# A change to a kernel

A Trainium2 kernel in Tile. Each change is traced through the code before it is run; then its result is given, and at the end why.

## The inputs

From the reference program:

~~~python
kernel_name = 'mk_perceiver_d2_seqx_r4_699a8a'
~~~

The reference program's inputs, by name, type and shape:

~~~text
x: float32 [16, 64, 256]
ctx_1024: float32 [16, 1024, 256]
fside_BxS2_0: float32 [16, 1024]
mask_BxS2_bf0: bool [16, 1024]
mask_BxS2_bk0: bool [16, 1024]
L0_xattn_Wq: float32 [256, 256]
L0_xattn_bq: float32 [256]
L0_xattn_Wkv: float32 [256, 512]
L0_xattn_bkv: float32 [512]
L0_xattn_Wout: float32 [256, 256]
L0_xattn_bout: float32 [256]
L0_attn_Wq: float32 [256, 256]
L0_attn_bq: float32 [256]
L0_attn_Wk: float32 [256, 256]
L0_attn_bk: float32 [256]
L0_attn_Wv: float32 [256, 256]
L0_attn_bv: float32 [256]
L0_ffn_w_router: float32 [256, 8]
L0_ffn_w1: float32 [8, 256, 1024]
L0_ffn_w2: float32 [8, 1024, 256]
L0_ffn_bias: float32 [1, 1, 256]
L1_xattn_Wq_w: float32 [256, 256]
L1_xattn_Wq_b: float32 [256]
L1_xattn_Wkv_w: float32 [512, 256]
L1_xattn_Wkv_b: float32 [512]
L1_xattn_out_w: float32 [256, 256]
L1_xattn_out_b: float32 [256]
L1_attn_w_qkv: float32 [256, 768]
L1_attn_w_proj: float32 [256, 256]
L1_attn_b_proj: float32 [256]
L1_ffn_w_gate: float32 [704, 256]
L1_ffn_w_up: float32 [704, 256]
L1_ffn_w_down: float32 [256, 704]
~~~

## The kernel

This version passes the check below. Parts that the changes do not touch are left out, as marked.

~~~python
from contextlib import ExitStack, contextmanager
import numpy as np
import concourse.bass as bass
import concourse.tile as tile
from concourse import mybir
from concourse._compat import with_exitstack
F32 = mybir.dt.float32
I32 = mybir.dt.int32
U32 = mybir.dt.uint32
U8 = mybir.dt.uint8
AF = mybir.ActivationFunctionType
ALU = mybir.AluOpType
AX = mybir.AxisListType
PSUM = bass.MemoryType.PSUM
DRAM = bass.MemoryType.DRAM
P = 128
B, SQ, SK, D = 16, 64, 1024, 256
H, HD = 16, 16
T = B * SQ
NT = T // P
KC = D // P
E, CAP, FF = 8, 256, 1024
NI = 704
BLK = 16
EPS = 1e-5
BIG = 1e30
_CONSTS = {}
_n = 0
for _name, _w in (
# ... lines 30 to 37 stand in the diff
    ("sin0", 16),
    ("cos1", 64),
    ("sin1", 64),
    ("parq", 2),
    ("iota8", 8),
# ... lines 43 to 48 stand in the diff
    _n += _w
NCONST = _n
COLB = ("L0_xattn_bq", "L0_xattn_bk", "L0_xattn_bv", "L0_attn_bq", "L0_attn_bk", "L1_xattn_bq", "L1_xattn_bk", "L1_xattn_bv")
ROWB = ("L0_xattn_bout", "L0_attn_bv", "L0_ffn_bias", "L1_xattn_out_b", "L1_attn_b_proj")
def _constants():
    c = np.zeros((P, NCONST), np.float32)
    def put(name, value):
        a, b = _CONSTS[name]
        c[:, a:b] = value
    p = np.arange(P)
# ... lines 59 to 67 stand in the diff
        if m % HD < HD // 2:
            r0[m + HD // 2, m] = -1.0
        else:
            r0[m - HD // 2, m] = 1.0
        if m % 2 == 0:
            r1[m + 1, m] = -1.0
        else:
# ... lines 75 to 78 left out
    with np.errstate(over="ignore"):
# ... lines 80 to 85 left out
    a1 = (np.arange(SQ, dtype=f32)[:, None] * theta1[None, :])[:, (p % HD) // 2].T
    put("cos1", np.cos(a1))
    put("sin1", np.sin(a1))
    par = np.stack([(p // HD) % 2 == j for j in range(2)], 1).astype(np.float32)
    put("parq", -(HD ** -0.5) * par)
    put("iota8", np.arange(E) - E)
    n = np.arange(NT)
# ... lines 93 to 98 stand in the diff
def kernel_body(ctx: ExitStack, tc: tile.TileContext, a: dict, out: bass.AP):
    nc = tc.nc
    cpool = ctx.enter_context(tc.tile_pool(name="cpool", bufs=1))
    xpool = ctx.enter_context(tc.tile_pool(name="xpool", bufs=1))
    small = ctx.enter_context(tc.tile_pool(name="small", bufs=3))
    dram = ctx.enter_context(tc.tile_pool(name="dram", bufs=1, space=DRAM))
    psum = {}
    @contextmanager
    def banks(s, t, o, m):
        with ExitStack() as st:
            for name, n in (("s", s), ("t", t), ("o", o), ("m", m)):
                psum[name] = st.enter_context(tc.tile_pool(name=f"ps_{name}", bufs=n, space=PSUM))
            yield
    consts = cpool.tile([P, NCONST], F32, name="consts")
    nc.gpsimd.dma_start(consts, a["consts"])
    def const(name):
        lo, hi = _CONSTS[name]
        return consts[:, lo:hi]
    ident = const("ident")
    eps = const("eps")
    xf = a["x"].rearrange("b s d -> (b s) d")
    of = out.rearrange("b s d -> (b s) d")
    x = [xpool.tile([P, D], F32, name=f"x_{n}") for n in range(NT)]
    colb = cpool.tile([P, KC * len(COLB)], F32, name="colb")
    rowb = cpool.tile([P, D * len(ROWB)], F32, name="rowb")
    def colbias(name, dt):
        j = KC * COLB.index(name) + dt
        return colb[:, j : j + 1]
# ... lines 127 to 145 stand in the diff
    wqkv = weight("L1_attn_w_qkv", 3 * D, nc.scalar)
    wproj = weight("L1_attn_w_proj", D, nc.scalar)
    turn = [0]
    def evacuate(dst, src, vector=None):
        turn[0] += 1
        if turn[0] % 2 if vector is None else vector:
            nc.vector.tensor_copy(dst, src)
        else:
            nc.scalar.copy(dst, src)
    def layernorm(pool):
        mv = small.tile([P, NT, 2], F32, name="mv")
        for n in range(NT):
            st = small.tile([P, 6], F32, name="bnst")
            nc.vector.bn_stats(st, x[n])
            nc.vector.bn_aggr(mv[:, n, :], st)
        sd = small.tile([P, NT], F32, name="sd")
        nc.scalar.activation(sd, mv[:, :, 1], AF.Sqrt, bias=eps)
        rstd = small.tile([P, NT], F32, name="rstd")
        nc.vector.reciprocal(rstd, sd)
        xn = pool.tile([P, NT, D], F32, name="xn")
        for n in range(NT):
            nc.vector.tensor_scalar(
# ... lines 168 to 173 stand in the diff
            pt = psum["t"].tile([P, 512], F32, name="pst")
            for c in range(KC):
                for j in range(2):
                    nc.tensor.transpose(
                        pt[:, (2 * c + j) * P : (2 * c + j + 1) * P],
                        xn[:, n + j, c * P : (c + 1) * P],
                        ident,
                    )
            if regroup:
                for c in range(KC):
                    evacuate(
                        xT[:, c, :].rearrange("p (s b) -> p b s", b=B)[:, 2 * n : 2 * n + 4, :],
                        pt[:, c * 256 : (c + 1) * 256].rearrange("p (b s) -> p b s", s=SQ),
                    )
            else:
                evacuate(xT[:, :, n * P : (n + 2) * P], pt.rearrange("p (c t) -> p c t", c=KC))
        return xT
    def project_rows(n, oT, w, bias):
        pm = psum["m"].tile([P, 512], F32, name="psm")
        for c in range(KC):
            nc.tensor.matmul(pm[:, :D], oT[:, c, :], w[:, c, :], start=(c == 0), stop=(c == KC - 1))
# ... lines 195 to 205 stand in the diff
                ctxT[b] = two.tile([P, KC, SK], F32, name="ctxT")
                nc.sync.dma_start(ctxT[b], a["ctxT"][b].rearrange("(c p) k -> p c k", p=P))
                m8 = two.tile([P, SK], U8, name="m8")
                nc.sync.dma_start(m8, a[mask][b].partition_broadcast(P))
                nb = two.tile([P, SK], F32, name="negb")
                if keep:
                    nc.gpsimd.tensor_scalar(nb, m8, -BIG, BIG, ALU.mult, ALU.add)
# ... lines 213 to 221 stand in the diff
                    kT[b] = two.tile([P, KC, SK], F32, name="kT")
                    v[b] = two.tile([P, NK, D], F32, name="v")
                pm = psum["m"].tile([P, 512], F32, name="psm")
                if step < 4:
                    dt, cols = step // 2, slice((step % 2) * 512, (step % 2 + 1) * 512)
                    for c in range(KC):
# ... lines 228 to 238 left out
                else:
                    k = 2 * (step - 4)
                    for j in range(2):
                        for c in range(KC):
                            nc.tensor.matmul(
                                pm[:, j * D : (j + 1) * D],
                                ctxT[b][:, c, (k + j) * P : (k + j + 1) * P],
                                wkv[:, c, D : 2 * D],
                                start=(c == 0),
# ... lines 248 to 280 stand in the diff
            mn, sums, es, eT, po, osb = {}, {}, {}, {}, {}, {}
            NG = 4
            def scores(b, dt, hf):
                if dt == 0 and hf == 0:
                    mn[b] = two.tile([P, 2, NP], F32, name="mn")
                    sums[b] = two.tile([P, NP], F32, name="sums")
                if hf == 0:
                    for g in range(NG):
                        es[b, dt, g] = wide.tile([P, SK], F32, name="e")
                cols = slice(hf * 512, (hf + 1) * 512)
                sc = [psum["s"].tile([P, 512], F32, name="pss") for _ in range(NG)]
                for g in range(NG):
# ... lines 293 to 299 stand in the diff
                    )
                for g in range(NG):
                    pr = dt * NG + g
                    e = es[b, dt, g]
                    nc.vector.tensor_tensor_reduce(
                        out=e[:, cols],
                        in0=sc[g],
                        in1=negb[b][:, cols],
                        scale=1.0,
# ... lines 309 to 323 left out
                eT[b, dt, k] = turned.tile([P, NG, P], F32, name="eT")
# ... lines 325 to 338 left out
            def outputs(b):
# ... lines 340 to 343 left out
                rec = two.tile([P, NP], F32, name="rec")
                nc.vector.reciprocal(rec, sums[b])
                if half == 0:
                    osb[n] = two.tile([P, NP, 2, HD], F32, name="osb")
# ... lines 348 to 361 left out
                pt = psum["t"].tile([P, 512], F32, name="pst")
                rows = osb[n].rearrange("p r j d -> p (r j d)")
                for c in range(KC):
                    nc.tensor.transpose(pt[:, c * P : (c + 1) * P], rows[:, c * P : (c + 1) * P], ident)
                oT = two.tile([P, KC, P], F32, name="oT")
                for c in range(KC):
                    nc.vector.tensor_scalar(
                        oT[:, c, :], pt[:, c * P : (c + 1) * P], colbias(bv, c), None, ALU.add
                    )
# ... lines 371 to 378 stand in the diff
                    vector = i % 2 == 1
                    if i + 2 < len(slots):
                        scores(*slots[i + 2])
                    for part in range(2):
                        if steps:
                            project(*steps.pop(0), vector)
                        if i < len(slots):
# ... lines 386 to 556 stand in the diff
            nc.tensor.transpose(pt[:, c * P : (c + 1) * P], oT[:, c, n * P : (n + 1) * P], ident)
        nc.vector.tensor_tensor(x[n], pt[:, :D], x[n], ALU.add)
    def rotated(pool, xT, w, b, dt, cols, rot, cos, sin, L):
        pm = psum["m"].tile([P, 512], F32, name="psm")
        for c in range(KC):
            nc.tensor.matmul(
# ... lines 563 to 569 left out
        pr = psum["m"].tile([P, 512], F32, name="psm")
        nc.tensor.matmul(pr, rot, y, start=True, stop=True)
        shape = [P, 512 // L, L]
        yc = pool.tile([P, 512], F32, name="yc")
# ... lines 574 to 579 left out
        ys = pool.tile([P, 512], F32, name="ys")
# ... lines 581 to 587 left out
    def column_attention(wq, wk, wv, bq, bk, bv, rot, cos, sin):
        with ExitStack() as st:
# ... lines 590 to 592 left out
            two = st.enter_context(tc.tile_pool(name="ca2", bufs=2, reuse_waits="tile"))
            kz = one.tile([P, KC, SQ, 2, B], F32, name="kz")
            qT = one.tile([P, KC, T], F32, name="qT")
            vz = one.tile([P, SQ // 4, H // 2, 2, HD], F32, name="vz")
            oT = one.tile([P, KC, T], F32, name="oT")
# ... lines 598 to 617 left out
            NQ = 8
            def project(dt, hf):
                cols = slice(hf * 512, (hf + 1) * 512)
                yc, ys = rotated(two, xT, wk, bk, dt, cols, rot, cos, sin, B)
                nc.vector.tensor_tensor(yc, yc, ys, ALU.add)
                y3 = yc.rearrange("p (s l) -> p s l", l=B)
                seqs = slice(hf * 32, (hf + 1) * 32)
                nc.gpsimd.tensor_scalar(kz[:, dt, seqs, 0, :], y3, const("parq")[:, 0:1], 1.0, ALU.mult, ALU.mult)
                nc.scalar.activation(kz[:, dt, seqs, 1, :], y3, AF.Copy, scale=const("parq")[:, 1:2])
                yc, ys = rotated(two, xT, wq, bq, dt, cols, rot, cos, sin, B)
                nc.vector.tensor_tensor(qT[:, dt, cols], yc, ys, ALU.add)
# ... lines 629 to 651 left out
            def weights(hf):
# ... lines 653 to 668 left out
                NB = W // B
# ... lines 670 to 675 left out
                mn = two.tile([P, NB], F32, name="mn")
# ... lines 677 to 679 left out
                sums = two.tile([P, NB], F32, name="sums")
# ... lines 681 to 684 left out
                eT = two.tile([P, NG, KC, NQ, B], F32, name="eT")
# ... lines 686 to 709 left out
            for hf in range(2):
                for dt in range(KC):
                    project(dt, hf)
                eT = weights(hf)
                for u in range(4 * hf, 4 * hf + 4):
                    values(u)
# ... lines 716 to 738 stand in the diff
        nc.vector.scalar_tensor_tensor(lo, hi, 2.0, lo, ALU.mult, ALU.add)
        nc.vector.scalar_tensor_tensor(
            hi.rearrange("p (g k) -> p g k", k=BLK),
            lo.rearrange("p (g k) -> p g k", k=BLK),
            0.5,
            scl.unsqueeze(2).to_broadcast(shape),
            ALU.mult,
            ALU.mult,
        )
        nc.vector.scalar_tensor_tensor(
            dst.bitcast(I32), src.bitcast(I32), -0x80000000, hi.bitcast(I32), ALU.bitwise_and, ALU.bitwise_or
        )
    def moe(between):
        with ExitStack() as st:
# ... lines 753 to 858 left out
                hT = two.tile([P, FF // P, CAP], F32, name="hT")
# ... lines 860 to 887 left out
            for n in range(NT):
                nc.gpsimd.tensor_tensor(x[n], x[n], rowbias("L0_ffn_bias"), ALU.add)
                for k in range(2):
                    g = four.tile([P, D], F32, name="g")
                    nc.gpsimd.indirect_dma_start(
# ... lines 893 to 895 left out
                        in_offset=bass.IndirectOffsetOnAxis(ap=get[:, k, n : n + 1], axis=0),
                        bounds_check=E * CAP - 1,
                        oob_is_err=False,
                    )
                    nc.vector.scalar_tensor_tensor(
                        x[n], g, wgt[k][:, n : n + 1], x[n], ALU.mult, ALU.add
# ... lines 902 to 908 stand in the diff
            xb[j * 512 : (j + 1) * 512, :].rearrange("(p r) d -> p (r d)", p=P), zero
        )
    ew = {}
    ewpool = []
    def load_expert(e):
        w1 = ewpool[0].tile([P, KC, FF], F32, name="w1")
        nc.sync.dma_start(w1, a["L0_ffn_w1"][e].rearrange("(c p) f -> p c f", p=P))
        w2 = ewpool[0].tile([P, FF // P, D], F32, name="w2")
        nc.sync.dma_start(w2, a["L0_ffn_w2"][e].rearrange("(f p) d -> p f d", p=P))
        ew[e] = (w1, w2)
    RG = 8
    PG = NI // RG
    NCH = (NI + P - 1) // P
    wgT = cpool.tile([P, KC, NI], F32, name="wgT")
    wuT = cpool.tile([P, KC, NI], F32, name="wuT")
    wdT = cpool.tile([P, NCH, D], F32, name="wdT")
    def quantize_weights(step, pool):
# ... lines 926 to 945 left out
        elif step < 6:
# ... lines 947 to 951 left out
            for g in range(0, NCH, 3):
                pt = psum["t"].tile([P, 512], F32, name="pst")
                for j in range(3):
                    w = min(P, NI - (g + j) * P)
                    nc.tensor.transpose(
                        pt[:w, j * P : (j + 1) * P], q[:, (g + j) * P : (g + j) * P + w], ident
                    )
# ... lines 959 to 1048 stand in the diff
        return v.reshape(KC, P).T
    bias = {
        "L0_xattn_bq": i["L0_xattn_bq"],
        "L0_xattn_bk": i["L0_xattn_bkv"][:D],
        "L0_xattn_bv": i["L0_xattn_bkv"][D:],
        "L0_attn_bq": i["L0_attn_bq"],
        "L0_attn_bk": i["L0_attn_bk"],
# ... lines 1056 to 1093 left out
~~~

## The check

Each version is built for the chip and then run in the instruction-level simulator with its race detector on. The run must end, and the outputs must be finite and agree with the reference within bounds. A version can fail by a data race, a semaphore race, a deadlock, NaN or inf, wrong values, a read of memory that it has not written, or a refusal by the build. The simulator fills memory that was never written with NaN and refuses most reads of bytes that still belong to an earlier tile. Tile gives a tile its slot at its first write; tiles of one tag take their slots in the order in which the code first writes them, while other ready work may be reordered; a deadlock over slots is found when the kernel is built. The race detector takes semaphore waits and drains, with what follows from them, as order. Queue order serves between TensorE's matmuls and transposes, except in the row-tile case below; on another engine it does not order a compute instruction's write after an earlier compute instruction's read, whatever the distance. It also counts as data races, when nothing orders them, two engines on one PSUM bank and 32-partition quadrant, reads included; two matmuls from different row tiles of one tiling mode into one bank and quadrant; and two Pool instructions in which different Q7 cores both read or both write the same 16 partitions, the cores being counted from each operand's start partition. A wait on an engine's compute instruction covers its earlier compute instructions. Most reads of SBUF or PSUM bytes last written under another tensor's name are refused, padding included.

## Change 1, to the kernel above

~~~diff
--- before.py
+++ after.py
@@ -30,8 +30,6 @@
     ("ident", 128),
     ("tri", 128),
     ("ones", 128),
-    ("mask0", 128),
-    ("mask1", 128),
     ("rot0", 128),
     ("rot1", 128),
     ("cos0", 16),
@@ -43,6 +41,7 @@
     ("oob", 16),
     ("par", 2),
     ("maskc", 16),
+    ("onz", 48),
     ("eps", 1),
 ):
     _CONSTS[_name] = (_n, _n + _w)
@@ -59,9 +58,6 @@
     put("ident", np.eye(P))
     put("tri", p[:, None] < p[None, :])
     put("ones", 1.0)
-    same = p[:, None] // 16 == p[None, :] // 16
-    put("mask0", np.where(same & (p[None, :] <= p[:, None]), 0.0, BIG))
-    put("mask1", np.where(p[:, None] // 64 == p[None, :] // 64, 0.0, BIG))
     r0 = np.zeros((P, P))
     r1 = np.zeros((P, P))
     for m in range(P):
@@ -93,6 +89,7 @@
     put("oob", np.stack([4096 + 2 * (n[None, :] * P + p[:, None]) + k for k in range(2)], 1).reshape(P, 16))
     put("par", par)
     put("maskc", np.where(np.arange(B)[None, :] <= p[:, None] % B, 0.0, BIG))
+    put("onz", np.repeat([1.0, 0.0, 1.0], HD))
     put("eps", EPS)
     return c
 @with_exitstack
@@ -127,19 +124,21 @@
     def rowbias(name):
         j = D * ROWB.index(name)
         return rowb[:, j : j + D]
-    def weight(name, cols, eng):
-        w = cpool.tile([P, KC, cols], F32, name=f"w_{name}")
+    first_layer = ExitStack()
+    wpool = first_layer.enter_context(tc.tile_pool(name="wpool", bufs=1))
+    def weight(name, cols, eng, pool=cpool):
+        w = pool.tile([P, KC, cols], F32, name=f"w_{name}")
         eng.dma_start(w, a[name].rearrange("(c p) n -> p c n", p=P))
         return w
-    w0kv = weight("L0_xattn_Wkv", 2 * D, nc.scalar)
+    w0kv = weight("L0_xattn_Wkv", 2 * D, nc.scalar, wpool)
     nc.scalar.dma_start(colb, a["colb"])
     for n in range(NT):
         nc.scalar.dma_start(x[n], xf[n * P : (n + 1) * P, :])
-    w0q = weight("L0_xattn_Wq", D, nc.scalar)
-    w0o = weight("L0_xattn_Wout", D, nc.scalar)
+    w0q = weight("L0_xattn_Wq", D, nc.scalar, wpool)
+    w0o = weight("L0_xattn_Wout", D, nc.scalar, wpool)
     nc.scalar.dma_start(rowb, a["rowb"].partition_broadcast(P))
-    wa = [weight(f"L0_attn_{s}", D, nc.scalar) for s in ("Wq", "Wk", "Wv")]
-    wr = weight("L0_ffn_w_router", E, nc.scalar)
+    wa = [weight(f"L0_attn_{s}", D, nc.scalar, wpool) for s in ("Wq", "Wk", "Wv")]
+    wr = weight("L0_ffn_w_router", E, nc.scalar, wpool)
     w1q = weight("L1_xattn_Wq_w", D, nc.scalar)
     w1kv = weight("L1_xattn_Wkv_w", 2 * D, nc.scalar)
     w1o = weight("L1_xattn_out_w", D, nc.scalar)
@@ -168,6 +167,29 @@
                 xn[:, n, :], x[n], mv[:, n, 0:1], rstd[:, n : n + 1], ALU.subtract, ALU.mult
             )
         return xn
+    def layernorm_rows(pool, n):
+        st = small.tile([P, 6], F32, name="bnst")
+        nc.vector.bn_stats(st, x[n])
+        mv = small.tile([P, 2], F32, name="mvr")
+        nc.vector.bn_aggr(mv, st)
+        va = small.tile([P, 1], F32, name="var")
+        nc.vector.tensor_scalar(va, mv[:, 1:2], EPS, None, ALU.add)
+        r = small.tile([P, 1], F32, name="rsd")
+        nc.gpsimd.tensor_scalar(r, mv[:, 1:2], EPS, -0.5, ALU.add, ALU.pow)
+        t = small.tile([P, 1], F32, name="nwt")
+        nc.vector.tensor_scalar(t, r, va, r, ALU.mult, ALU.mult)
+        nc.vector.tensor_scalar(t, t, -0.5, 1.5, ALU.mult, ALU.add)
+        nc.vector.tensor_tensor(r, r, t, ALU.mult)
+        xn = pool.tile([P, D], F32, name="xnr")
+        nc.vector.tensor_scalar(xn, x[n], mv[:, 0:1], r, ALU.subtract, ALU.mult)
+        return xn
+    def transposed_rows(pool, xn, vector=None):
+        pt = psum["t"].tile([P, 512], F32, name="pst")
+        for c in range(KC):
+            nc.tensor.transpose(pt[:, c * P : (c + 1) * P], xn[:, c * P : (c + 1) * P], ident)
+        xT = pool.tile([P, KC, P], F32, name="xTr")
+        evacuate(xT, pt[:, : 2 * P].rearrange("p (c t) -> p c t", c=KC), vector)
+        return xT
     def transposed(pool, xn, name, regroup=False):
         xT = pool.tile([P, KC, T], F32, name=name)
         for n in range(0, NT, 2):
@@ -195,11 +217,10 @@
         t = small.tile([P, D], F32, name="prow")
         nc.vector.tensor_tensor(t, pm[:, :D], bias, ALU.add)
         nc.gpsimd.tensor_tensor(x[n], x[n], t, ALU.add)
-    def cross_attention(layer, wq, wkv, wo, bq, bk, bv, bo, mask, keep, bias):
+    def cross_attention(layer, wq, wkv, wo, bq, bk, bv, bo, mask, keep, bias, after):
         with ExitStack() as st:
-            one = st.enter_context(tc.tile_pool(name=f"xa1_{layer}", bufs=1))
             two = st.enter_context(tc.tile_pool(name=f"xa2_{layer}", bufs=2))
-            ctxT, negb, kT, v = {}, {}, {}, {}
+            ctxT, negb, kT, v, qm = {}, {}, {}, {}, {}
             NP = H // 2
             NK = SK // P
             def load(b):
@@ -213,9 +234,11 @@
                 else:
                     nc.gpsimd.tensor_scalar(nb, m8, BIG, 0.0, ALU.mult, ALU.add)
                 if bias is not None:
-                    ab = one.tile([P, SK], F32, name="ab")
-                    nc.sync.dma_start(ab, a[bias][b].partition_broadcast(P))
-                    nc.gpsimd.tensor_tensor(nb, nb, ab, ALU.subtract)
+                    for h in range(2):
+                        cols = slice(h * 512, (h + 1) * 512)
+                        ab = two.tile([P, 512], F32, name="ab")
+                        nc.sync.dma_start(ab, a[bias][b, cols].partition_broadcast(P))
+                        nc.gpsimd.tensor_tensor(nb[:, cols], nb[:, cols], ab, ALU.subtract)
                 negb[b] = nb
             def project(b, step, vector=None):
                 if step == 0:
@@ -248,33 +271,32 @@
                                 stop=(c == KC - 1),
                             )
                     evacuate(v[b][:, k : k + 2, :], pm.rearrange("p (k d) -> p k d", k=2), vector)
-            load(0)
-            for step in range(NP):
-                project(0, step)
-            load(1)
-            qm = one.tile([P, KC, B, 2, SQ], F32, name="qm")
-            with tc.tile_pool(name=f"xa0_{layer}", bufs=1) as first:
-                xT = transposed(first, layernorm(first), "xT")
+            def queries(n):
+                xn = layernorm_rows(two, n)
+                yield
+                xT = transposed_rows(two, xn)
+                yield
+                pm = psum["m"].tile([P, 512], F32, name="psm")
                 for dt in range(KC):
-                    for hf in range(2):
-                        pm = psum["m"].tile([P, 512], F32, name="psm")
-                        for c in range(KC):
-                            nc.tensor.matmul(
-                                pm,
-                                wq[:, c, dt * P : (dt + 1) * P],
-                                xT[:, c, hf * 512 : (hf + 1) * 512],
-                                start=(c == 0),
-                                stop=(c == KC - 1),
-                            )
-                        for j in range(2):
-                            nc.vector.tensor_scalar(
-                                qm[:, dt, hf * 8 : (hf + 1) * 8, j, :],
-                                pm.rearrange("p (b q) -> p b q", q=SQ),
-                                colbias(bq, dt),
-                                const("parq")[:, j : j + 1],
-                                ALU.add,
-                                ALU.mult,
-                            )
+                    for c in range(KC):
+                        nc.tensor.matmul(
+                            pm[:, dt * P : (dt + 1) * P],
+                            wq[:, c, dt * P : (dt + 1) * P],
+                            xT[:, c, :],
+                            start=(c == 0),
+                            stop=(c == KC - 1),
+                        )
+                qm[n] = two.tile([P, KC, 2, 2, SQ], F32, name="qm")
+                for dt in range(KC):
+                    for j in range(2):
+                        nc.vector.tensor_scalar(
+                            qm[n][:, dt, :, j, :],
+                            pm[:, dt * P : (dt + 1) * P].rearrange("p (b q) -> p b q", q=SQ),
+                            colbias(bq, dt),
+                            const("parq")[:, j : j + 1],
+                            ALU.add,
+                            ALU.mult,
+                        )
             wide = st.enter_context(tc.tile_pool(name=f"xa3_{layer}", bufs=8))
             turned = st.enter_context(tc.tile_pool(name=f"xa4_{layer}", bufs=8))
             slots = [(b, dt, hf) for b in range(B) for dt in range(KC) for hf in range(2)]
@@ -293,7 +315,7 @@
                     r = 32 * g
                     nc.tensor.matmul(
                         sc[g],
-                        qm[r : r + 32, dt, b, :, :].rearrange("p j q -> p (j q)"),
+                        qm[b // 2][r : r + 32, dt, b % 2, :, :].rearrange("p j q -> p (j q)"),
                         kT[b][r : r + 32, dt, cols],
                         start=True,
                         stop=True,
@@ -371,8 +393,22 @@
                 yield
                 project_rows(n, oT, wo, rowbias(bo))
             steps = [(b, step) for b in range(B) for step in range(NP)][NP:]
-            ending = []
+            chains = []
+            def advance():
+                for o in list(chains):
+                    if next(o, o) is o:
+                        chains.remove(o)
+            def end(b):
+                yield from outputs(b)
+                if b % 2 == 1:
+                    yield from after(b // 2, two)
+            load(0)
             with tc.manual_schedule(engines={mybir.EngineType.PE}):
+                chains.append(queries(0))
+                for step in range(NP):
+                    project(0, step)
+                    advance()
+                load(1)
                 scores(*slots[0])
                 scores(*slots[1])
                 for i in range(len(slots) + 1):
@@ -386,171 +422,21 @@
                             b, dt, hf = slots[i]
                             for k in (4 * hf + 2 * part, 4 * hf + 2 * part + 1):
                                 transpose_keys(b, dt, k, vector)
-                    for o in list(ending):
-                        if next(o, o) is o:
-                            ending.remove(o)
+                    advance()
                     if i > 0:
                         b, dt, hf = slots[i - 1]
                         for k in range(4 * hf, 4 * hf + 4):
                             attend(b, dt, k)
                         if dt == KC - 1 and hf == 1:
-                            ending.append(outputs(b))
-                            next(ending[-1])
+                            chains.append(end(b))
+                            next(chains[-1])
                     if i % 4 == 0 and i // 4 + 2 < B:
                         load(i // 4 + 2)
-                while ending:
-                    for o in list(ending):
-                        if next(o, o) is o:
-                            ending.remove(o)
-    def self_attention(layer, regroup, wq, wk, wv, bq, bk, bv, rot, cos, sin, L, mask, extra, finish):
-        with ExitStack() as st:
-            one = st.enter_context(tc.tile_pool(name=f"sa1_{layer}", bufs=1))
-            two = st.enter_context(tc.tile_pool(name=f"sa2_{layer}", bufs=2))
-            wide = st.enter_context(tc.tile_pool(name=f"sa3_{layer}", bufs=3))
-            xn = layernorm(one)
-            xT = transposed(one, xn, "xT", regroup)
-            qm = one.tile([P, KC, 2, T], F32, name="qm")
-            kT = one.tile([P, KC, T], F32, name="kT")
-            for w, b, is_q in ((wq, bq, True), (wk, bk, False)):
-                for dt in range(KC):
-                    for hf in range(2):
-                        cols = slice(hf * 512, (hf + 1) * 512)
-                        pm = psum["m"].tile([P, 512], F32, name="psm")
-                        for c in range(KC):
-                            nc.tensor.matmul(
-                                pm, w[:, c, dt * P : (dt + 1) * P], xT[:, c, cols], start=(c == 0), stop=(c == KC - 1)
-                            )
-                        y = two.tile([P, 512], F32, name="y")
-                        if b is None:
-                            nc.scalar.copy(y, pm)
-                        else:
-                            nc.scalar.activation(y, pm, AF.Identity, bias=colbias(b, dt))
-                        pr = psum["m"].tile([P, 512], F32, name="psm")
-                        nc.tensor.matmul(pr, rot, y, start=True, stop=True)
-                        shape = [P, 512 // L, L]
-                        yc = two.tile([P, 512], F32, name="yc")
-                        nc.gpsimd.tensor_tensor(
-                            yc.rearrange("p (s l) -> p s l", l=L),
-                            y.rearrange("p (s l) -> p s l", l=L),
-                            cos.unsqueeze(1).to_broadcast(shape),
-                            ALU.mult,
-                        )
-                        ys = two.tile([P, 512], F32, name="ys")
-                        nc.vector.tensor_tensor(
-                            ys.rearrange("p (s l) -> p s l", l=L),
-                            pr.rearrange("p (s l) -> p s l", l=L),
-                            sin.unsqueeze(1).to_broadcast(shape),
-                            ALU.mult,
-                        )
-                        if is_q:
-                            yq = two.tile([P, 512], F32, name="yq")
-                            nc.vector.tensor_tensor(yq, yc, ys, ALU.add)
-                            for j in range(2):
-                                nc.gpsimd.tensor_scalar(
-                                    qm[:, dt, j, cols], yq, const("parq")[:, j : j + 1], 1.0, ALU.mult, ALU.mult
-                                )
-                        else:
-                            nc.vector.tensor_tensor(kT[:, dt, cols], yc, ys, ALU.add)
-            v = one.tile([P, NT, D], F32, name="v")
-            for n in range(0, NT, 2):
-                pm = psum["m"].tile([P, 512], F32, name="psm")
-                for j in range(2):
-                    for c in range(KC):
-                        nc.tensor.matmul(
-                            pm[:, j * D : (j + 1) * D],
-                            xT[:, c, (n + j) * P : (n + j + 1) * P],
-                            wv[:, c, :],
-                            start=(c == 0),
-                            stop=(c == KC - 1),
-                        )
-                if bv is None:
-                    evacuate(v[:, n : n + 2, :], pm.rearrange("p (k d) -> p k d", k=2))
-                else:
-                    nc.vector.tensor_tensor(
-                        v[:, n : n + 2, :],
-                        pm.rearrange("p (k d) -> p k d", k=2),
-                        bv.unsqueeze(1).to_broadcast([P, 2, D]),
-                        ALU.add,
-                    )
-            for n in range(NT):
-                tok = slice(n * P, (n + 1) * P)
-                po = psum["o"].tile([P, D], F32, name="pso")
-                mn = two.tile([P, H], F32, name="mn")
-                sums = two.tile([P, H], F32, name="sums")
-                for r in range(4):
-                    heads = [dt * 8 + r * 2 + j for dt in range(KC) for j in range(2)]
-                    sc = psum["s"].tile([P, 512], F32, name="pss")
-                    e = wide.tile([P, 512], F32, name="e")
-                    for i, h in enumerate(heads):
-                        nc.tensor.matmul(
-                            sc[:, i * P : (i + 1) * P],
-                            qm[32 * r : 32 * r + 32, h // 8, h % 2, tok],
-                            kT[32 * r : 32 * r + 32, h // 8, tok],
-                            start=True,
-                            stop=True,
-                        )
-                    for i, h in enumerate(heads):
-                        cols = slice(i * P, (i + 1) * P)
-                        nc.vector.tensor_tensor_reduce(
-                            out=e[:, cols],
-                            in0=sc[:, cols],
-                            in1=mask,
-                            scale=1.0,
-                            scalar=3e38,
-                            op0=ALU.add,
-                            op1=ALU.min,
-                            accum_out=mn[:, h : h + 1],
-                        )
-                        nc.scalar.activation(
-                            e[:, cols],
-                            e[:, cols],
-                            AF.Exp,
-                            scale=-1.0,
-                            bias=mn[:, h : h + 1],
-                            accum_out=sums[:, h : h + 1],
-                        )
-                    pt = psum["t"].tile([P, 512], F32, name="pst")
-                    for i in range(4):
-                        nc.tensor.transpose(pt[:, i * P : (i + 1) * P], e[:, i * P : (i + 1) * P], ident)
-                    eT = wide.tile([P, 4, P], F32, name="eT")
-                    evacuate(eT, pt.rearrange("p (k q) -> p k q", k=4))
-                    for i, h in enumerate(heads):
-                        nc.tensor.matmul(
-                            po[:, h * HD : (h + 1) * HD],
-                            eT[:, i, :],
-                            v[:, n, h * HD : (h + 1) * HD],
-                            start=True,
-                            stop=True,
-                        )
-                rec = two.tile([P, H], F32, name="rec")
-                if extra:
-                    nc.vector.tensor_scalar(sums, sums, 1.0, None, ALU.add)
-                nc.vector.reciprocal(rec, sums)
-                osb = two.tile([P, D], F32, name="osb")
-                nc.vector.tensor_tensor(
-                    osb.rearrange("p (h d) -> p h d", d=HD),
-                    po.rearrange("p (h d) -> p h d", d=HD),
-                    rec.unsqueeze(2).to_broadcast([P, H, HD]),
-                    ALU.mult,
-                )
-                pt = psum["t"].tile([P, 512], F32, name="pst")
-                for c in range(KC):
-                    nc.tensor.transpose(pt[:, c * P : (c + 1) * P], osb[:, c * P : (c + 1) * P], ident)
-                if n == 0:
-                    oT = one.tile([P, KC, T], F32, name="oT")
-                for c in range(KC):
-                    if regroup:
-                        evacuate(
-                            oT[:, c, :].rearrange("p (b s) -> p s b", s=SQ)[:, n * 8 : (n + 1) * 8, :],
-                            pt[:, c * P : (c + 1) * P].rearrange("p (s b) -> p s b", b=B),
-                        )
-                    else:
-                        evacuate(oT[:, c, tok], pt[:, c * P : (c + 1) * P])
-                if not regroup:
-                    finish(n, oT)
-            if regroup:
-                for n in range(NT):
-                    finish(n, oT)
+                    if i % 8 == 0 and i // 8 + 1 < NT:
+                        chains.append(queries(i // 8 + 1))
+                        next(chains[-1])
+                while chains:
+                    advance()
     def finish_rows(n, oT):
         pt = psum["t"].tile([P, 512], F32, name="pst")
         for c in range(KC):
@@ -716,23 +602,24 @@
                 attend(hf, eT)
             for n in range(NT):
                 finish_rows(n, oT)
-    def fp4(pool, dst, src, rows, n, tag):
+    def fp4(pool, dst, src, rows, n, tag, most=None):
         nb = n // BLK
+        most = most or n
         shape = [rows, nb, BLK]
-        av = pool.tile([P, n], F32, name=f"av{tag}")[:rows]
+        av = pool.tile([P, most], F32, name=f"av{tag}")[:rows, :n]
         a3 = av.rearrange("p (g k) -> p g k", k=BLK)
         nc.scalar.activation(av, src, AF.Abs)
-        scl = pool.tile([P, nb], F32, name=f"scl{tag}")[:rows]
+        scl = pool.tile([P, most // BLK], F32, name=f"scl{tag}")[:rows, :nb]
         nc.vector.tensor_reduce(scl, a3, AX.X, ALU.max)
         nc.vector.tensor_scalar(scl, scl, 1.0 / 6.0, 1e-12, ALU.mult, ALU.max)
-        rsc = pool.tile([P, nb], F32, name=f"rsc{tag}")[:rows]
+        rsc = pool.tile([P, most // BLK], F32, name=f"rsc{tag}")[:rows, :nb]
         nc.vector.reciprocal(rsc, scl)
         nc.vector.tensor_tensor(a3, a3, rsc.unsqueeze(2).to_broadcast(shape), ALU.mult)
-        hi = pool.tile([P, n], F32, name=f"hi{tag}")[:rows]
+        hi = pool.tile([P, most], F32, name=f"hi{tag}")[:rows, :n]
         nc.vector.tensor_scalar(hi, av, 5.0, 2.0, ALU.is_gt, ALU.mult)
         nc.vector.scalar_tensor_tensor(hi, av, 3.5, hi, ALU.is_gt, ALU.add)
         nc.vector.scalar_tensor_tensor(hi, av, 2.5, hi, ALU.is_gt, ALU.add)
-        lo = pool.tile([P, n], F32, name=f"lo{tag}")[:rows]
+        lo = pool.tile([P, most], F32, name=f"lo{tag}")[:rows, :n]
         nc.vector.tensor_scalar(lo, av, 1.75, None, ALU.is_gt)
         for mid in (1.25, 0.75, 0.25):
             nc.vector.scalar_tensor_tensor(lo, av, mid, lo, ALU.is_gt, ALU.add)
@@ -902,7 +789,7 @@
                     )
     xb = dram.tile([E * CAP, D], F32, name="xb")
     yb = dram.tile([E * CAP, D], F32, name="yb")
-    zero = cpool.tile([P, 4 * D], F32, name="zero")
+    zero = wpool.tile([P, 4 * D], F32, name="zero")
     nc.gpsimd.memset(zero, 0.0)
     for j in range(4):
         nc.gpsimd.dma_start(
@@ -959,90 +846,221 @@
                 for j in range(3):
                     w = min(P, NI - (g + j) * P)
                     evacuate(wdT[:w, g + j, t * P : (t + 1) * P], pt[:w, j * P : (j + 1) * P])
-    def feed_forward():
-        with ExitStack() as st:
-            one = st.enter_context(tc.tile_pool(name="ff1", bufs=1))
-            two = st.enter_context(tc.tile_pool(name="ff2", bufs=2))
-            NH = NI // 2
-            xn = layernorm(one)
-            xq = one.tile([P, NT, D], F32, name="xq")
-            for n in range(0, NT, 2):
-                fp4(
-                    two,
-                    xq[:, n : n + 2, :].rearrange("p n d -> p (n d)"),
-                    xn[:, n : n + 2, :].rearrange("p n d -> p (n d)"),
-                    P,
-                    2 * D,
-                    "x",
+    def last_layers(one):
+        NG = 4
+        wq, wk, wv = (wqkv[:, :, i * D : (i + 1) * D] for i in range(3))
+        rot, cos, sin = const("rot1"), const("cos1"), const("sin1")
+        onz = const("onz")
+        vzs = [one.tile([P, H // 2, 3, HD], F32, name=f"vz{i}") for i in range(2)]
+        for vz in vzs:
+            nc.gpsimd.memset(vz, 0.0)
+        NH = NI // 2
+        def row_attention(n, two):
+            vz = vzs[n % 2]
+            xn = layernorm_rows(two, n)
+            yield
+            xT = transposed_rows(two, xn)
+            yield
+            pm = psum["m"].tile([P, 512], F32, name="psm")
+            for i, (w, dt) in enumerate((w, dt) for w in (wq, wk) for dt in range(KC)):
+                for c in range(KC):
+                    nc.tensor.matmul(
+                        pm[:, i * P : (i + 1) * P],
+                        w[:, c, dt * P : (dt + 1) * P],
+                        xT[:, c, :],
+                        start=(c == 0),
+                        stop=(c == KC - 1),
+                    )
+            yy = one.tile([P, 2, 512], F32, name="ra")
+            y, yc = yy[:, 0, :], yy[:, 1, :]
+            nc.scalar.copy(y, pm)
+            shape = [P, 8, SQ]
+            nc.gpsimd.tensor_tensor(
+                yc.rearrange("p (s l) -> p s l", l=SQ),
+                y.rearrange("p (s l) -> p s l", l=SQ),
+                cos.unsqueeze(1).to_broadcast(shape),
+                ALU.mult,
+            )
+            yield
+            pr = psum["m"].tile([P, 512], F32, name="psm")
+            nc.tensor.matmul(pr, rot, y, start=True, stop=True)
+            nc.vector.tensor_tensor(
+                y.rearrange("p (s l) -> p s l", l=SQ),
+                pr.rearrange("p (s l) -> p s l", l=SQ),
+                sin.unsqueeze(1).to_broadcast(shape),
+                ALU.mult,
+            )
+            kT = one.tile([P, KC, P], F32, name="rkT")
+            nc.vector.tensor_tensor(kT.rearrange("p c t -> p (c t)"), yc[:, 256:], y[:, 256:], ALU.add)
+            nc.vector.tensor_tensor(yc[:, :256], yc[:, :256], y[:, :256], ALU.add)
+            qm = one.tile([P, KC, 2, 2, SQ], F32, name="rqm")
+            for j in range(2):
+                nc.gpsimd.tensor_scalar(
+                    qm[:, :, :, j, :],
+                    yc[:, :256].rearrange("p (c s l) -> p c s l", c=KC, l=SQ),
+                    const("parq")[:, j : j + 1],
+                    1.0,
+                    ALU.mult,
+                    ALU.mult,
                 )
-            xT = transposed(one, xq, "xT")
-            for n in range(NT):
-                tok = slice(n * P, (n + 1) * P)
-                h = two.tile([P, NI], F32, name="h")
-                for g in range(2):
-                    cols = slice(g * NH, (g + 1) * NH)
-                    pg = psum["s"].tile([P, 512], F32, name="pss")[:, :NH]
-                    pu = psum["m"].tile([P, 512], F32, name="psm")[:, :NH]
-                    for ps, w in ((pg, wgT), (pu, wuT)):
-                        for c in range(KC):
+            yield
+            pm = psum["m"].tile([P, 512], F32, name="psm")
+            for c in range(KC):
+                nc.tensor.matmul(pm[:, :D], xT[:, c, :], wv[:, c, :], start=(c == 0), stop=(c == KC - 1))
+            pv = pm[:, :D].rearrange("p (r j d) -> p r j d", j=2, d=HD)
+            for j in range(2):
+                nc.scalar.copy(vz[:, :, 2 * j, :], pv[:, :, j, :])
+            yield
+            sc = [psum["s"].tile([P, 512], F32, name="pss") for _ in range(NG)]
+            for dt in range(KC):
+                for i in range(2):
+                    for g in range(NG):
+                        r = slice(32 * g, 32 * g + 32)
+                        o = (dt * 2 + i) * SQ
+                        nc.tensor.matmul(
+                            sc[g][:, o : o + SQ],
+                            qm[r, dt, i, :, :].rearrange("p j q -> p (j q)"),
+                            kT[r, dt, i * SQ : (i + 1) * SQ],
+                            start=True,
+                            stop=True,
+                        )
+            e = one.tile([P, NG, 4, SQ], F32, name="ra")
+            for g in range(NG):
+                s3 = sc[g][:, :256].rearrange("p (s l) -> p s l", l=SQ)
+                mn = two.tile([P, 4], F32, name="rmn")
+                nc.vector.tensor_reduce(mn, s3, AX.X, ALU.min)
+                nc.vector.tensor_tensor(
+                    e[:, g, :, :], s3, mn.unsqueeze(2).to_broadcast([P, 4, SQ]), ALU.subtract
+                )
+            e2 = e.rearrange("p g s l -> p (g s l)")
+            nc.scalar.activation(e2, e2, AF.Exp, scale=-1.0)
+            yield
+            eT = one.tile([P, KC, NG, P], F32, name="turned")
+            for dt in range(KC):
+                pt = psum["t"].tile([P, 512], F32, name="pst")
+                for g in range(NG):
+                    nc.tensor.transpose(
+                        pt[:, g * P : (g + 1) * P],
+                        e[:, g, 2 * dt : 2 * dt + 2, :].rearrange("p s l -> p (s l)"),
+                        ident,
+                    )
+                evacuate(eT[:, dt, :, :], pt.rearrange("p (g q) -> p g q", g=NG), False)
+            yield
+            po = [psum["s"].tile([P, 512], F32, name="pss") for _ in range(2)]
+            for dt in range(KC):
+                for j in range(2):
+                    for g in range(NG):
+                        for i in range(2):
+                            r = slice(i * SQ, (i + 1) * SQ)
                             nc.tensor.matmul(
-                                ps, xT[:, c, tok], w[:, c, cols], start=(c == 0), stop=(c == KC - 1)
+                                po[i][32 * g : 32 * g + 32, dt * SQ : (dt + 1) * SQ],
+                                vz[r, dt * NG + g, j : j + 2, :].rearrange("p z d -> p (z d)"),
+                                eT[r, dt, g, j * SQ : (j + 1) * SQ],
+                                start=(j == 0),
+                                stop=(j == 1),
                             )
-                    nc.scalar.activation(h[:, cols], pg, AF.Silu)
-                    nc.vector.tensor_tensor(h[:, cols], pu, h[:, cols], ALU.mult)
-                hq = two.tile([P, NI], F32, name="hq")
-                fp4(two, hq, h, P, NI, "h")
-                hT = two.tile([P, NCH, P], F32, name="hT")
-                for g in range(0, NCH, 3):
-                    pt = psum["t"].tile([P, 512], F32, name="pst")
-                    for j in range(3):
-                        w = min(P, NI - (g + j) * P)
-                        nc.tensor.transpose(
-                            pt[:w, j * P : (j + 1) * P], hq[:, (g + j) * P : (g + j) * P + w], ident
+            for j in range(2):
+                for g in range(NG):
+                    for i in range(2):
+                        r = slice(i * SQ, (i + 1) * SQ)
+                        nc.tensor.matmul(
+                            po[i][32 * g : 32 * g + 32, P : 2 * P].rearrange("p (t q) -> p t q", q=SQ),
+                            onz[r, j * HD : j * HD + 32],
+                            eT[r, :, g, j * SQ : (j + 1) * SQ],
+                            start=(j == 0),
+                            stop=(j == 1),
                         )
-                    if g + 3 < NCH:
-                        evacuate(hT[:, g : g + 3, :], pt[:, : 3 * P].rearrange("p (j t) -> p j t", j=3))
-                    else:
-                        evacuate(hT[:, g : g + 2, :], pt[:, : 2 * P].rearrange("p (j t) -> p j t", j=2))
-                        w = NI - (g + 2) * P
-                        evacuate(hT[:w, g + 2, :], pt[:w, 2 * P : 3 * P])
-                py = psum["o"].tile([P, D], F32, name="pso")
-                for j in range(NCH):
-                    w = min(P, NI - j * P)
-                    nc.tensor.matmul(
-                        py, hT[:w, j, :], wdT[:w, j, :], start=(j == 0), stop=(j == NCH - 1)
-                    )
-                y = two.tile([P, D], F32, name="yout")
-                nc.vector.tensor_tensor(y, py, x[n], ALU.add)
-                nc.sync.dma_start(of[tok, :], y)
-    with banks(4, 2, 1, 1):
-        cross_attention(
-            0, w0q, w0kv, w0o, "L0_xattn_bq", "L0_xattn_bk", "L0_xattn_bv", "L0_xattn_bout",
-            "mask_BxS2_bf0", False, None,
-        )
-    with tc.tile_pool(name="ew", bufs=2) as pool:
-        ewpool.append(pool)
-        load_expert(0)
-        load_expert(1)
+            oT = two.tile([P, KC, P], F32, name="oT")
+            for i in range(2):
+                rec = two.tile([P, P], F32, name="rrec")
+                nc.vector.reciprocal(rec, po[i][:, P : 2 * P])
+                nc.vector.tensor_tensor(
+                    oT[:, :, i * SQ : (i + 1) * SQ],
+                    po[i][:, :P].rearrange("p (t q) -> p t q", q=SQ),
+                    rec.rearrange("p (t q) -> p t q", q=SQ),
+                    ALU.mult,
+                )
+            yield
+            project_rows(n, oT, wproj, rowbias("L1_attn_b_proj"))
+            yield
+        def feed_forward(n, two):
+            tok = slice(n * P, (n + 1) * P)
+            xn = layernorm_rows(two, n)
+            xq = two.tile([P, D], F32, name="xnr")
+            fp4(one, xq, xn, P, D, "h", NI)
+            yield
+            xT = transposed_rows(two, xq)
+            yield
+            h = one.tile([P, NI], F32, name="h")
+            for g in range(2):
+                cols = slice(g * NH, (g + 1) * NH)
+                pg = psum["m"].tile([P, 512], F32, name="psm")[:, :NH]
+                pu = psum["t"].tile([P, 512], F32, name="pst")[:, :NH]
+                for ps, w in ((pg, wgT), (pu, wuT)):
+                    for c in range(KC):
+                        nc.tensor.matmul(
+                            ps, xT[:, c, :], w[:, c, cols], start=(c == 0), stop=(c == KC - 1)
+                        )
+                nc.scalar.activation(h[:, cols], pg, AF.Silu)
+                nc.vector.tensor_tensor(h[:, cols], pu, h[:, cols], ALU.mult)
+                yield
+            for g in range(2):
+                cols = slice(g * NH, (g + 1) * NH)
+                fp4(one, h[:, cols], h[:, cols], P, NH, "h", NI)
+                yield
+            hT = one.tile([P, 8, P], F32, name="turned")
+            for g in range(0, NCH, 3):
+                pt = psum["t"].tile([P, 512], F32, name="pst")
+                for j in range(3):
+                    w = min(P, NI - (g + j) * P)
+                    nc.tensor.transpose(
+                        pt[:w, j * P : (j + 1) * P], h[:, (g + j) * P : (g + j) * P + w], ident
+                    )
+                if g + 3 < NCH:
+                    evacuate(hT[:, g : g + 3, :], pt[:, : 3 * P].rearrange("p (j t) -> p j t", j=3), False)
+                else:
+                    evacuate(hT[:, g : g + 2, :], pt[:, : 2 * P].rearrange("p (j t) -> p j t", j=2), False)
+                    w = NI - (g + 2) * P
+                    evacuate(hT[:w, g + 2, :], pt[:w, 2 * P : 3 * P], False)
+            yield
+            py = psum["m"].tile([P, 512], F32, name="psm")[:, :D]
+            for j in range(NCH):
+                w = min(P, NI - j * P)
+                nc.tensor.matmul(py, hT[:w, j, :], wdT[:w, j, :], start=(j == 0), stop=(j == NCH - 1))
+            y = two.tile([P, D], F32, name="xnr")
+            nc.vector.tensor_tensor(y, py, x[n], ALU.add)
+            nc.sync.dma_start(of[tok, :], y)
+        def chain(n, two):
+            yield from row_attention(n, two)
+            yield from feed_forward(n, two)
+        return chain
+    def nothing(n, two):
+        return iter(())
+    with first_layer:
         with banks(4, 2, 1, 1):
-            column_attention(
-                *wa, "L0_attn_bq", "L0_attn_bk", rowbias("L0_attn_bv"),
-                const("rot0"), const("cos0"), const("sin0"),
+            cross_attention(
+                0, w0q, w0kv, w0o, "L0_xattn_bq", "L0_xattn_bk", "L0_xattn_bv", "L0_xattn_bout",
+                "mask_BxS2_bf0", False, None, nothing,
             )
-        with banks(3, 2, 1, 2), tc.tile_pool(name="qw", bufs=1) as qpool:
-            moe(lambda e: quantize_weights(e, qpool))
-    with banks(4, 2, 1, 1):
+        with tc.tile_pool(name="ew", bufs=2) as pool:
+            ewpool.append(pool)
+            load_expert(0)
+            load_expert(1)
+            with banks(4, 2, 1, 1):
+                column_attention(
+                    *wa, "L0_attn_bq", "L0_attn_bk", rowbias("L0_attn_bv"),
+                    const("rot0"), const("cos0"), const("sin0"),
+                )
+            with banks(3, 2, 1, 2), tc.tile_pool(name="qw", bufs=1) as qpool:
+                moe(lambda e: quantize_weights(e, qpool))
+    with (
+        banks(4, 2, 1, 1),
+        tc.tile_pool(name="ll1", bufs=1) as one,
+    ):
         cross_attention(
             1, w1q, w1kv, w1o, "L1_xattn_bq", "L1_xattn_bk", "L1_xattn_bv", "L1_xattn_out_b",
-            "mask_BxS2_bk0", True, "fside_BxS2_0",
+            "mask_BxS2_bk0", True, "fside_BxS2_0", last_layers(one),
         )
-    with banks(3, 2, 1, 2):
-        self_attention(
-            1, False, wqkv[:, :, :D], wqkv[:, :, D : 2 * D], wqkv[:, :, 2 * D :], None, None, None,
-            const("rot1"), const("cos1"), const("sin1"), SQ, const("mask1"), False,
-            lambda n, oT: project_rows(n, oT[:, :, n * P : (n + 1) * P], wproj, rowbias("L1_attn_b_proj")),
-        )
-        feed_forward()
 def _layout(inputs):
     i = {k: np.asarray(v) for k, v in inputs.items()}
     def col(v):
~~~

### Trace

1. Hunks in order.
 - Constants: mask0 and mask1 go, `onz` (48 columns) arrives, so every later column offset shifts through `_CONSTS`.
 - Layer-0 weights and `zero` move from `cpool` to a new `wpool`, closed by `with first_layer:`.
 - New `layernorm_rows` (tags bnst, mvr, var, rsd, nwt, xnr) and `transposed_rows` (bank t, tag xTr).
 - `cross_attention`: `ab` is halved, `qm` becomes per row tile (two buffers), and `queries`, `end` and `advance` interleave as chains under PE manual order.
 - `self_attention` goes. `fp4` gains `most`.
 - `last_layers`: `row_attention` and `feed_forward` per row tile, with pool `ll1` (bufs=1) and PSUM tags s, t, m.

2. Constants. `put("onz", np.repeat([1.0, 0.0, 1.0], HD))` fills 48 columns. j=0 takes columns 0:32 (ones, zeros) and j=1 takes 16:48 (zeros, ones). The printed users of mask1 went with `self_attention`. No printed line reads mask0.

3. `wpool`. Its tiles are w0kv, w0q, w0o, wa, wr and zero. All printed uses precede the end of `with first_layer`. It was opened after cpool, xpool, small and dram, and the pools opened inside close before it. Later tiles over those bytes are written before read: `vzs` by memset, the rest by their producers.

4. `layernorm_rows`. r = (var+eps)^-0.5 on Pool, then t = r·va·r, t = 1.5-0.5t, r = r·t, one Newton step. The pointer scalars are all fp32. Would Pool refuse `ALU.pow`? The Trainium skill does not say. The operands are SBUF [P,1] from partition 0, so nothing printed makes it illegal.

5. Query timing. `queries(0)` has three segments inside the eight opening `advance()` calls, so qm[0] exists before `scores(*slots[0])`. queries(n) starts at i=8(n-1) and ends at 8n-6; scores for b=2n are issued at i=8n-2. The last start is i=48, n=7. qm(n+2) is written at i=8n+10, and qm(n)'s last reader was at 8n+5, so two slots suffice. The index `qm[b // 2][..., b % 2]` matches `rearrange("p (b q)")`.

6. Chains in one iteration. The odd-b chain starts every 8 iterations. Counting from its layernorm, segments are: 1 norm, 2 xT, 3 q and k, 4 rotation, 5 v, 6 scores, 7 eT, 8 po, 9 projection, 10 norm and fp4, 11 xT, 12-13 h, 14-15 fp4, 16 hT, 17 output. Row tile n at segment t stands beside n+1 at t-8, and n runs first in the list.

7. Tag "turned", one slot: can it lock? At t=15 eT(n+1) is written. At t=16 hT(n) needs the slot while eT(n+1)'s readers, the po matmuls of segment 8, come later in the code. PE does hT(n)'s transposes into two t tiles (bufs=2), which need no hT slot, then proceeds to segment 8 of n+1. Those matmuls need two s banks, which `tensor_tensor_reduce` frees independently. Their end releases eT(n+1), and ACT evacuates. Chains between them in the list (queries, the even b) are finished by then. The cycle does not close. hT(n) is read at t=17, before eT(n+2) at t=23.

8. The t tiles just before. Key transposes at i need `xa4` slots: four live from i-1 until `attend` after `advance()`, four new, total 8 = bufs. So the t banks drain.

9. Tag xnr, two slots. At t=10 F1(n) takes xn and xq while xn(n+1) still awaits its transposes in segment 2, which follow. xq waits for those PE transposes, and they need nothing from F1, which has no PE instruction. With a queries tile live too, its transposes are likewise independent. `y` at t=17 waits at most for such tiles. The number of `yield`s in `outputs` is partly left out, but no offset makes a PE instruction wait for itself through xnr or xTr.

10. Tags "ra", rkT, rqm, h. yy spans segments 3-4, e spans 6-7, and the next yy comes 8 later; both are 4096 bytes. rkT and rqm span 4-6. h spans 12-16 and its next use is 8 after 12. fp4 temporaries are used whole within segments 10, 14 and 15. The in-place rotation `y = pr*sin` follows PE's and Pool's reads of y by tracked dependencies.

11. Score banks. `sc[g]` takes only row tile g (K=32), one bank each, four banks; its regions are disjoint columns 0-255 with start=True and no accumulation. `tensor_reduce` reads only those 256. Different row tiles never share a bank, which is what the Trainium skill (TensorE page on PSUM) asks.

12. Output banks. `po[i]` takes only row tile i (K=64), and g picks quadrant 32g. In a quadrant: dt=0 j=0 starts on columns 0-63, j=1 adds; dt=1 does the same on 64-127; then the sums on 128-255. Each start follows the completed earlier group, so the zero-region clearing described in the Trainium skill (PSUM) harms no open group. All 128 partitions and 256 columns are written before `reciprocal`.

13. Values. e's partition is (j q) and its columns (i l), so after transposing the partition is (i l), and eT[r,dt,g,j] meets `vz[r, dt*NG+g, j:j+2]` = (v0,0) or (0,v1). The output partition is 32g+16j+d, the right channel. parq is negative, so min and exp(-(s-min)) give softmax. The 64-key blocks replace mask1 exactly. NI/2=352 is 22 whole blocks, so fp4 halves keep the blocks; in place, `Abs` reads first and the final op is elementwise. hT chunk 5 is written and read at 64 partitions.

14. Operand rules. Each DVE op has at most one PSUM tensor input (s3, pu, py, po, pr). Pool operands are SBUF. The matmul output [32, 2, 64] agrees with the moving `eT[r, :, g, ...]`.

15. Space, layer 1, bytes per partition, printed tiles only. cpool: consts 3572, colb 64, rowb 5120, weights 16384, wgT/wuT/wdT 17408 = 42548. x 8192. small about 3936. xa2: 38560 x 2 = 77120. xa3 32768. xa4 16384. ll1: vz 3072, ra 4096, rkT 1024, rqm 2048, turned 4096, four of 2816, scales about 384 = 25984. The sum is 206932. The Trainium skill (SBUF) puts usable space at about 208 KiB, 212992, so roughly 5.9 KiB remain. Left-out lines could add small tiles, but nothing printed exceeds it. Layer 0's cross-attention lacks ll1 and ab and adds wpool 18496, which is less.

16. Weighing. No printed line gives a race, unwritten read or wrong index. The riskiest new access is hT(n) taking "turned" while eT(n+1) is unread; the adjacent `po` matmuls, independent of hT, close it. The residual risks are the space margin and the Pool `pow`. The forecast is a pass.

Verdict before the run: it passes the check (chance of passing: 71 in 100).

### Result

The version was refused by the build.

~~~text
AssertionError: tensor_scalar on nc.gpsimd: op0=add and op1=pow must each be one of bypass, add, subtract, mult, max, min, is_equal, is_gt, is_ge, is_le, is_lt, the Pool engine's TENSOR_SCALAR op set (neuron-cc: NCC_IXCG966 "Instruction engine check failed (Pool)"; a bit-vector op pair is a Vector-engine-only form there, NCC_IBIR766). not_equal and the bit-vector ops run on nc.vector.tensor_scalar; divide, pow, mod and abs_max on neither engine's tensor_scalar
  line 410, in cross_attention: advance()
  line 399, in advance: if next(o, o) is o:
  line 275, in queries: xn = layernorm_rows(two, n)
  line 178, in layernorm_rows: nc.gpsimd.tensor_scalar(r, mv[:, 1:2], EPS, -0.5, ALU.add, ALU.pow)
~~~

## Trying a fix

The build rejects `nc.gpsimd.tensor_scalar(r, mv[:, 1:2], EPS, -0.5, ALU.add, ALU.pow)`: `op1=pow` is outside Pool's set, and the message bars `pow` from the Vector form too. Step 4 asked the question but took the operation as legal. The change put this line in `layernorm_rows`; the first `advance()` runs `queries(0)`, which reaches it before any row attention. `last_layers` uses the same helper, so one mend serves all. No other printed line uses `pow`. A repair has to supply (var+eps)^-0.5 without `pow` in a `tensor_scalar`, per row tile. `va` already holds var+eps, and the kernel's own `layernorm` takes `AF.Sqrt` and then a Vector reciprocal. Doing that into `t` and `r` keeps the helper, its Newton step and the chains, and needs no new tile.

~~~diff
--- before.py
+++ after.py
@@ -176,6 +176,7 @@
         nc.vector.tensor_scalar(va, mv[:, 1:2], EPS, None, ALU.add)
         r = small.tile([P, 1], F32, name="rsd")
-        nc.gpsimd.tensor_scalar(r, mv[:, 1:2], EPS, -0.5, ALU.add, ALU.pow)
         t = small.tile([P, 1], F32, name="nwt")
+        nc.scalar.activation(t, va, AF.Sqrt)
+        nc.vector.reciprocal(r, t)
         nc.vector.tensor_scalar(t, r, va, r, ALU.mult, ALU.mult)
         nc.vector.tensor_scalar(t, t, -0.5, 1.5, ALU.mult, ALU.add)
~~~

`AF.Sqrt` and the reciprocal are both used by the kernel that passed, so the refusal should go. The Newton step then reads a written `r` and overwrites `t` after its reader, which Tile orders. No tile is added, so step 15's total stays. The new ACT instruction depends only on statistics and cannot close a slot cycle. What remains is what the early refusal hid: the matmuls with 64 rows and 32 columns, the slots of `xTr`, and the space margin. A pass is somewhat likelier than not. Chance of passing: 62 in 100.

The patched version passed the check.

The run confirms that the refusal is gone and that nothing it hid fails the check; the patched version was not run on a chip. The patch cures the fault for the check, but the root no longer stays off ScalarE. "Depends only on statistics" is false: `t` also waits for its slot, with `bufs=3`.

## Why change 1 failed

The case turns on a rule in the message: the op set belongs to the engine's `tensor_scalar`, so legal operands do not make an op legal. Before the change, the printed Pool calls of that form kept to `mult` and `add`, and `layernorm` took its root on ScalarE and inverted it on the Vector engine. The refusal comes while the instruction is being created, before any scheduling.

On a chip. The build refuses this version, so no program exists and nothing reaches a chip.

The trace in hindsight. Step 4 went wrong. It asked "Would Pool refuse `ALU.pow`?" and closed with "nothing printed makes it illegal". Finding no prohibition was taken for permission. Operand dtype, memory and partition were checked, but whether the engine has the op was not.

The printed code gave a warning: `pow` on Pool was new to it, while `layernorm` already showed a proven way to the root, the one the patched version takes.

Step 14 repeated the gap: "Pool operands are SBUF" tests memory only. Step 16 listed `pow` merely as residual and ranked the "turned" slot as riskiest, although a refusal at instruction creation precedes every slot question. The patched version passed with that slot and the pools as they were, so neither the slot nor the space margin was a fault for the check.

The sum of 206932 bytes adds up. Step 9's "no offset" claims too much. With seven `yield`s in `outputs`, a `queries` matmul in PE's fixed order would wait for one of two `xTr` slots, both of whose last readers (segment 13 of row tile n and segment 5 of n+1) come an iteration later on PE. Part of `outputs` is left out, so that its real count avoids this rests on the run that passed. The trace named no second fault, and the run showed none.

To carry over. When a change puts an ALU op on an engine's `tensor_scalar` where the kernel has not used it before, check that op against that engine's op set as well as its operands. If no such support is established, keep the question open as a build risk.
